# A change to a kernel

A Trainium2 kernel in raw Bass. Each change is traced through the code before it is run; then its result is given, and at the end why.

## The inputs

From the reference program:

~~~python
kernel_name = 'mk_vit_tower_cls_d1_tok_img512_r4_df463e'
~~~

The reference program's inputs, by name, type and shape:

~~~text
x: float32 [16, 1, 128, 128]
cls_tok: float32 [1, 1, 128]
L0_tok_W1_w: float32 [128, 256]
L0_tok_W1_b: float32 [128]
L0_tok_W1_sw: float32 [128, 256]
L0_tok_W1_sb: float32 [128]
L0_tok_W2_w: float32 [128, 256]
L0_tok_W2_b: float32 [128]
L0_tok_W2_sw: float32 [128, 256]
L0_tok_W2_sb: float32 [128]
L0_tok_W3_w: float32 [128, 128]
L0_tok_W3_b: float32 [128]
L0_tok_eps_in1: float32 [256]
L0_tok_eps_out1: float32 [128]
L0_tok_eps_in2: float32 [256]
L0_tok_eps_out2: float32 [128]
L0_attn_w_qkv: float32 [128, 384]
L0_attn_w_out: float32 [128, 128]
L0_attn_b_out: float32 [128]
L0_attn_norm_g: float32 [1, 8, 1, 1]
L0_attn_norm_b: float32 [1, 8, 1, 1]
L0_ffn_router_w: float32 [128, 8]
L0_ffn_w1: float32 [8, 128, 512]
L0_ffn_b1: float32 [8, 512]
L0_ffn_w2: float32 [8, 512, 128]
L0_ffn_b2: float32 [8, 128]
L0_ffn_gamma: float32 [8, 128]
L0_ffn_beta: float32 [8, 128]
~~~

## The kernel

This version passes the check below. Parts that the changes do not touch are left out, as marked.

~~~python
from contextlib import ExitStack
import numpy as np
import concourse.bass as bass
from concourse import mybir
F32 = mybir.dt.float32
F32R = mybir.dt.float32r
U32 = mybir.dt.uint32
ALU = mybir.AluOpType
ACT = mybir.ActivationFunctionType
AX = mybir.AxisListType
P = 128
IMAGES, SIDE, PATCH = 16, 128, 16
GRID = SIDE // PATCH
PATCHES = GRID * GRID
TOKENS = IMAGES * PATCHES
FEATURES = PATCH * PATCH
HALVES = FEATURES // P
TILES = TOKENS // P
CLS = TILES
BANK = 512
CHUNKS = TOKENS // BANK
CT = TILES // CHUNKS
HEADS, HD = 8, 16
HP = HEADS // 2
KEYS = PATCHES + 1
GROUPS = 4
GI = IMAGES // GROUPS
EXPERTS, HIDDEN = 8, 512
FT = HIDDEN // P
LN1_EPS, LN2_EPS, ATT_EPS, MOE_EPS = 1e-5, 1e-5, 1e-8, 1e-6
EXP_CAP = 16384.0
NOISE_COLS = [("w", 4 * P), ("sw", 4 * P), ("ei", 4), ("eo_row", 2 * P), ("eo_col", 2), ("b", 2), ("sb", 2)]
BODY_COLS = [("w3T", P), ("b3", P), ("pos", P), ("ident", P), ("cls", P), ("wq", P), ("wk", P), ("wv", P),
# ... lines 34 to 36 left out
def columns(spec):
    at, found = 0, {}
    for name, width in spec:
        found[name] = (at, at + width)
        at += width
    return found, at
NOISE_AT, NOISE_W = columns(NOISE_COLS)
BODY_AT, BODY_W = columns(BODY_COLS)
def vit_tower(nc, patches, noise, body, b1, w1b1, w2, gb2, out):
    ctx = ExitStack()
    with ctx:
        def sb(name, shape, dtype=F32):
            return ctx.enter_context(nc.sbuf_tensor(name, shape, dtype))
        def sem(name):
            return ctx.enter_context(nc.semaphore(name))
# ... lines 52 to 56 left out
        NFW = NF1 - NF0
# ... lines 58 to 65 left out
        S = sb("S", [P, GROUPS, HP, GI, KEYS])
        SQ = sb("SQ", [P, GROUPS, HP * GI * KEYS])
# ... lines 68 to 95 left out
        NS = GROUPS * HP * GI
# ... lines 97 to 103 left out
        bmask = sb("bmask", [P, HP, KEYS])
        oT = xT_oT[:, :].rearrange("p (a i r) -> p a i r", a=2, i=IMAGES)
        wout_par = sb("wout_par", [P, 2, P])
        acc = sb("acc", [P, TILES + 1, P])
        x2 = sb("x2", [P, TILES + 1, P])
        x2T = sb("x2T", [P, TOKENS])
        x2T_hi = sb("x2T_hi", [P, TOKENS], F32R)
        x2T_lo = sb("x2T_lo", [P, TOKENS], F32R)
        x2T_cls = sb("x2T_cls", [P, 1])
        b1_sb = sb("b1_sb", [EXPERTS, HIDDEN])
        x2T_each = sb("x2T_each", [P, EXPERTS, EXPERTS])
        cls_units_sb = sb("cls_units_sb", [EXPERTS, HIDDEN])
        cls_hid = sb("cls_hid", [P, FT, EXPERTS])
        cls_hid_each = sb("cls_hid_each", [P, FT, EXPERTS, EXPERTS])
# ... lines 118 to 134 left out
        sel = sb("sel", [P, 2, TILES + 1, EXPERTS])
        gate = sb("gate", [P, TILES + 1, EXPERTS])
        gateT = sb("gateT", [P, P])
        w1_all = sb("w1_all", [P, EXPERTS, HIDDEN + FT])
        w1_in = [sb(f"w1_in{b}", [P, HIDDEN + FT]) for b in range(2)]
        w2_all = sb("w2_all", [P, EXPERTS, FT, P])
        w1_hi = [sb(f"w1_hi{b}", [P, HIDDEN], F32R) for b in range(2)]
        w1_lo = [sb(f"w1_lo{b}", [P, HIDDEN], F32R) for b in range(2)]
        gb2_in = [sb(f"gb2_in{b}", [P, 2, P]) for b in range(2)]
        V_BANK = [4, 5, 6, 4]
        WARM = 16
        LN_TILES = [(CLS, CLS + 1), (0, CT), (CT, 2 * CT)]
        hid = [attnT[:, FT * c:FT * (c + 1), :] for c in range(CHUNKS)]
        S_flat = S[:, :, :, :, :].rearrange("p g h i k -> p (g h i k)")
        def over_S(n):
            return S_flat[:, n * BANK:(n + 1) * BANK].rearrange("p (t d) -> p t d", d=P)
# ... lines 151 to 161 left out
        ps = ctx.enter_context(nc.psum_tensor("ps", [P, 8, BANK], F32))
        def nz(name):
            a, b = NOISE_AT[name]
            return noise_sb[:, a:b]
        def bd(name, rows=P):
            a, b = BODY_AT[name]
            return body_sb[0:rows, a:b]
        def fz(name):
            a, b = NOISE_AT[name]
            return f_noise[:, a - NF0:b - NF0]
# ... lines 172 to 174 left out
        w1_in_loaded = [sem("w1_in_loaded0"), sem("w1_in_loaded1")]
# ... lines 176 to 191 left out
            sem("T_masked"), sem("squared"), sem("var_done"), sem("sd_done"), sem("rs_done"), sem("rg_done"))
        S_scaled, attn_done = sem("S_scaled"), sem("attn_done")
        sq_sum = sem("sq_sum")
        attnT_ps, attnT_done = sem("attnT_ps"), sem("attnT_done")
        o_ps, o_done, proj_ps, acc_done = sem("o_ps"), sem("o_done"), sem("proj_ps"), sem("acc_done")
        ln2_stats, ln2_ve, ln2_rstd, x2_done = sem("ln2_stats"), sem("ln2_ve"), sem("ln2_rstd"), sem("x2_done")
        x2T_ps, x2T_done, x2T_hi_done, x2T_lo_done = (
            sem("x2T_ps"), sem("x2T_done"), sem("x2T_hi_done"), sem("x2T_lo_done"))
        logits_ps, routing, exp_gate, gates_done = sem("logits_ps"), sem("routing"), sem("exp_gate"), sem("gates_done")
        w1_hi_done, w1_lo_done = sem("w1_hi_done"), sem("w1_lo_done")
        hid_ps, hid_done = sem("hid_ps"), sem("hid_done")
        b1_in = sem("b1_in")
        x2T_cls_done, x2T_each_done = sem("x2T_cls_done"), sem("x2T_each_done")
        cls_units_ps, cls_units_done, cls_hid_ps, cls_hid_done, cls_hid_each_done = (
            sem("cls_units_ps"), sem("cls_units_done"), sem("cls_hid_ps"), sem("cls_hid_done"),
            sem("cls_hid_each_done"))
        cls_y_ps, cls_row_done, cls_ve_done, cls_rs_done = (
            sem("cls_y_ps"), sem("cls_row_done"), sem("cls_ve_done"), sem("cls_rs_done"))
# ... lines 210 to 212 left out
        x2b_done, y_stats, y_parts, y_var, y_ve, y_rs, y_a, u_done, moe_acc = (
            sem("x2b_done"), sem("y_stats"), sem("y_parts"), sem("y_var"), sem("y_ve"), sem("y_rs"), sem("y_a"), sem("u_done"),
            sem("moe_acc"))
# ... lines 216 to 221 left out
        def _(sp):
            sp.dma_start(noise_sb[:, :], noise).then_inc(noise_in, 16)
            for c in range(CHUNKS):
                sp.dma_start(xT[:, c, :, :], patches[:, c, :, :]).then_inc(patches_in[c], 16)
            sp.dma_start(body_sb[:, :], body).then_inc(body_in, 16)
            sp.dma_start(b1_sb[:, :], b1).then_inc(b1_in, 16)
            sp.dma_start(w1_all[:, :, :], w1b1).then_inc(w1_loaded, 16)
            sp.dma_start(w2_all[:, :, :, :], w2).then_inc(w2_loaded, 16)
            def load_expert(e, b):
                sp.dma_start(w1_in[b][:, :], w1b1[:, bass.ds(e, 1), :].rearrange("p a n -> p (a n)")
                             ).then_inc(w1_in_loaded[b], 16)
                sp.dma_start(gb2_in[b][:, :, :], gb2[bass.ds(e, 1), :, :].to_broadcast([P, 2, P])
                             ).then_inc(gb2_loaded[b], 16)
            for b in range(2):
                load_expert(b, b)
            with sp.Fori(0, EXPERTS // 2 - 1) as it:
                for b in range(2):
                    sp.wait_ge(moe_acc, 2 * (2 * it + b + 1))
                    load_expert(2 * it + b + 2, b)
            sp.wait_ge(final_done, CHUNKS + 1)
            sp.dma_start(out[:, 0:1, :].rearrange("t r d -> r t d"),
                         acc[0:1, CLS:CLS + 1, :].to_broadcast([1, IMAGES, P])).then_inc(stored, 16)
            for c in range(CHUNKS):
                sp.wait_ge(*[(last_acc, 1), (moe_acc, 2 * EXPERTS - 1)][c])
                for b in range(2):
                    rows = acc[PATCHES * b:PATCHES * (b + 1), CT * c:CT * (c + 1), :]
                    dst = out[2 * CT * c + b:2 * CT * (c + 1):2, 1:KEYS, :].rearrange("t r d -> r t d")
                    sp.dma_start(dst, rows).then_inc(stored, 16)
            sp.wait_ge(stored, 16 * (2 * CHUNKS + 1))
        @block.gpsimd
        def _(pool):
            nc.gpsimd.memset(minus_half[:, :], -0.5).then_inc(pow_const, 1)
            pool.wait_ge(pow_const, 1)
            def ln_power(stats, ve_sem, out_sem, eps, n):
                a, b = LN_TILES[n]
                pool.wait_ge(stats, n + 1)
                nc.gpsimd.tensor_scalar(ve[:, a:b], mv[:, a:b, 1], eps, None, ALU.add).then_inc(ve_sem, 1)
                pool.wait_ge(ve_sem, n + 1)
                nc.gpsimd.tensor_tensor(rstd[:, a:b], ve[:, a:b], minus_half[:, a:b], ALU.pow).then_inc(out_sem, 1)
            ln_power(ln_stats, ln_ve, ln_rstd, LN1_EPS, 0)
            for c in range(CHUNKS):
                sl = slice(c * BANK, (c + 1) * BANK)
                pool.wait_ge(mish_dve, 3 * c + 2)
                pool.wait_ge(gate_read, c + 1)
                nc.gpsimd.tensor_tensor(gn_sb[:, sl], g_sb[:, sl], n_sb[:, sl], ALU.mult).then_inc(gn_done, 1)
                if c == 0:
                    pool.wait_ge(xn_done, 1)
                    ln_power(ln2_stats, ln2_ve, ln2_rstd, LN2_EPS, 0)
            for n in (1, 2):
                ln_power(ln_stats, ln_ve, ln_rstd, LN1_EPS, n)
            def centre_masked(g):
                pool.wait_ge(S_centred, g + 1)
                t = S[:, g, :, :, :].rearrange("p h i k -> p (h i) k")
                nc.gpsimd.tensor_tensor(t, t, bd("mask").unsqueeze(1).to_broadcast([P, HP * GI, KEYS]), ALU.mult
                                        ).then_inc(T_masked, 1)
            def scale(g):
                pool.wait_ge(rg_done, g + 1)
                t = S[:, g, :, :, :].rearrange("p h i k -> p (h i) k")
                r = rg[:, g * HP * GI:(g + 1) * HP * GI].unsqueeze(2).to_broadcast([P, HP * GI, KEYS])
                nc.gpsimd.tensor_tensor(t, t, r, ALU.mult).then_inc(S_scaled, 1)
            centre_masked(0)
            centre_masked(1)
            scale(0)
            pool.wait_ge(h_done, CHUNKS)
            pool.wait_ge(body_in, 16)
            nc.gpsimd.tensor_tensor(hb[:, 0:TILES, :], h[:, 0:TILES, :],
                                    bd("bout").unsqueeze(1).to_broadcast([P, TILES, P]), ALU.add
# ... lines 289 to 291 left out
                scale(g - 1)
            scale(GROUPS - 1)
            nc.gpsimd.tensor_tensor(beta_sel[0:E0, :, :], bd("beta_rep", E0).unsqueeze(1).to_broadcast([E0, TILES, P]),
                                    bd("sel", E0)[:, 0:TILES].unsqueeze(2).to_broadcast([E0, TILES, P]), ALU.mult
                                    ).then_inc(beta_sel_done, 1)
            ln_power(ln2_stats, ln2_ve, ln2_rstd, LN2_EPS, 1)
            def w1_low(e, b):
                pool.wait_ge(w1_hi_done, e + 1)
                nc.gpsimd.tensor_tensor(w1_lo[b][:, :], w1_in[b][:, 0:HIDDEN], w1_hi[b][:, :].bitcast(F32),
                                        ALU.subtract).then_inc(w1_lo_done, 1)
            def x2_low(c):
                sl = slice(c * BANK, (c + 1) * BANK)
                pool.wait_ge(x2T_hi_done, c + 1)
                nc.gpsimd.tensor_tensor(x2T_lo[:, sl], x2T[:, sl], x2T_hi[:, sl].bitcast(F32), ALU.subtract
                                        ).then_inc(x2T_lo_done, 1)
            pool.wait_ge(w1_in_loaded[0], 16)
            w1_low(0, 0)
            x2_low(0)
            ln_power(ln2_stats, ln2_ve, ln2_rstd, LN2_EPS, 2)
            x2_low(1)
            def expert(it, b, split_next, first=False, last=False):
                e = 2 * it + b
                pool.wait_ge(gb2_loaded[b], 16 * (it + 1))
                for c in range(CHUNKS):
                    if first:
                        pool.wait_ge(attnT_ps, IMAGES)
                        pool.wait_ge(x2_done, CT * (c + 1) + 1)
                    else:
                        pool.wait_ge(y_read, 2 * e + c - 1)
                    nc.gpsimd.tensor_tensor(x2b[c], x2[:, CT * c:CT * (c + 1), :],
                                            gb2_in[b][:, 1:2, :].to_broadcast([P, CT, P]), ALU.add
                                            ).then_inc(x2b_done, 1)
                if split_next:
                    w1_low(e + 1, 1 - b)
                if first:
                    pool.wait_ge(cls_ve_done, 1)
                    pool.wait_ge(w1_lo_done, 2)
                    nc.gpsimd.tensor_tensor(cls_rs[E0:E1, :], cls_ve[E0:E1, :], minus_half[E0:E1, 0:1], ALU.pow
                                            ).then_inc(cls_rs_done, 1)
                    pool.wait_ge(cls_rs_done, 1)
                for c in range(CHUNKS):
                    n = 2 * e + c + 1
                    pool.wait_ge(y_ve, n)
                    nc.gpsimd.tensor_tensor(yrs[c][:, :], yve[c][:, :], minus_half[:, 0:CT], ALU.pow
                                            ).then_inc(y_rs, 1)
                    pool.wait_ge(y_rs, n)
                    if first:
                        pool.wait_ge(gates_done, 1)
                    nc.gpsimd.tensor_tensor(ya[c][:, :].unsqueeze(2), yrs[c][:, :].unsqueeze(2),
                                            gate[:, CT * c:CT * (c + 1), bass.ds(e, 1)], ALU.mult).then_inc(y_a, 1)
                    if last and c == 0:
                        pool.wait_ge(last_scaled, 1)
                        pool.wait_ge(moe_acc, 2 * (EXPERTS - 1))
                        nc.gpsimd.tensor_tensor(acc[:, 0:CT, :], acc[:, 0:CT, :], u_scaled, ALU.add
                                                ).then_inc(last_acc, 1)
            expert(0, 0, True, first=True)
            expert(0, 1, True)
            with pool.Fori(1, EXPERTS // 2 - 1) as it:
                for b in range(2):
                    expert(it, b, True)
            expert(EXPERTS // 2 - 1, 0, True)
            expert(EXPERTS // 2 - 1, 1, False, last=True)
        @block.scalar
        def _(act):
            act.wait_ge(zeros_set, 2)
            nc.scalar.activation(table_scrap[:, 0:1], zeros[:, 0:1], ACT.Sqrt)
            act.wait_ge(noise_in, 16)
            nc.scalar.activation(f_sign[:, :], noise_sb[:, NF0:NF1], ACT.Sign).then_inc(f_parts, 1)
            act.wait_ge(f_abs_done, 1)
            nc.scalar.activation(f_root[:, :], f_abs[:, :], ACT.Sqrt).then_inc(f_parts, 1)
            nc.scalar.activation(table_scrap[:, 1:2], zeros[:, 0:1], ACT.Exp)
            def gate_parts(c):
                sl = slice(c * BANK, (c + 1) * BANK)
                act.wait_ge(gate_ps, c + 1)
                nc.scalar.activation(e_sb[:, sl], ps[:, 2 * c, :], ACT.Exp, bias=b_noisy[:, 0:1]).then_inc(exp_done, 1)
                nc.scalar.activation(g_sb[:, sl], ps[:, 2 * c, :], ACT.Identity, bias=b_noisy[:, 0:1]
                                     ).then_inc(gate_read, 1)
            act.wait_ge(b_done, 1)
            gate_parts(0)
            act.wait_ge(xnT_ps, 1)
            nc.scalar.copy(xnT[:, :, PATCHES:KEYS], ps[:, 7, 0:1].unsqueeze(1).to_broadcast([P, IMAGES, 1])
                           ).then_inc(xnT_done, 1)
            act.wait_ge(cls_ps, 1)
            nc.scalar.activation(v_cls_b[:, :], ps[:, 7, 2:3], ACT.Copy, scale=bd("b_col")).then_inc(cls_done, 1)
            nc.scalar.copy(kT[:, :, PATCHES:KEYS], ps[:, 7, 1:2].unsqueeze(1).to_broadcast([P, IMAGES, 1])
                           ).then_inc(cls_done, 1)
            gate_parts(1)
            act.wait_ge(x2T_ps, 1)
            nc.scalar.copy(x2T_cls[:, :], ps[:, 7, 3:4]).then_inc(x2T_cls_done, 1)
            def copy_norm(c):
                act.wait_ge(xnT_ps, c + 2)
                nc.scalar.copy(xnT[:, 8 * c:8 * (c + 1), 0:PATCHES],
                               ps[:, 6, :].rearrange("p (i r) -> p i r", r=PATCHES)).then_inc(xnT_done, 1)
            def copy_q(c):
                act.wait_ge(q_ps, c + 1)
                for a in range(2):
                    nc.scalar.activation(qTm[:, c * 8:(c + 1) * 8, a, :],
                                         ps[:, [2, 6][c], :].rearrange("p (i r) -> p i r", r=PATCHES), ACT.Copy,
                                         scale=bd("par_scaled")[:, a:a + 1]).then_inc(q_done, 1)
            def copy_k(c):
                act.wait_ge(k_ps, c + 1)
                nc.scalar.copy(kT[:, 8 * c:8 * (c + 1), 0:PATCHES],
                               ps[:, 4 + c, :].rearrange("p (i r) -> p i r", r=PATCHES)).then_inc(k_done, 1)
            def copy_v(g):
                act.wait_ge(v_ps, g + 1)
                nc.scalar.copy(v[:, g * GI:(g + 1) * GI, :],
                               ps[0:KEYS, V_BANK[g], :].rearrange("p (i d) -> p i d", d=P)).then_inc(v_done, 1)
            def square(g):
                act.wait_ge(T_masked, g + 1)
                nc.scalar.activation(SQ[:, g, :], S[:, g, :, :, :].rearrange("p h i k -> p (h i k)"), ACT.Square
                                     ).then_inc(squared, 1)
            def root(g):
                cols = slice(g * HP * GI, (g + 1) * HP * GI)
                act.wait_ge(var_done, g + 1)
                nc.scalar.activation(sd[:, cols], var[:, cols], ACT.Sqrt).then_inc(sd_done, 1)
            def copy_attnT(n):
                act.wait_ge(attnT_ps, n + 1)
                if n >= 8:
                    act.wait_ge(o_ps, (n - 8) // GI + 1)
                nc.scalar.copy(attnT[0:KEYS, n % 8, :], ps[0:KEYS, 4 + n % 2, :]).then_inc(attnT_done, 1)
            def copy_o(g):
                act.wait_ge(o_ps, g + 1)
                nc.scalar.copy(oT[:, :, g * GI:(g + 1) * GI, :].rearrange("p a i r -> p i a r"),
                               ps[:, 6 + g % 2, :].rearrange("p (i a r) -> p i a r", a=2, r=PATCHES)
                               ).then_inc(o_done, 1)
# ... lines 417 to 423 left out
            copy_v(0)
            root(0)
            copy_v(1)
            square(1)
            copy_v(2)
            copy_v(3)
            act.wait_ge(w1_in_loaded[0], 16)
            nc.scalar.copy(w1_hi[0][:, :], w1_in[0][:, 0:HIDDEN]).then_inc(w1_hi_done, 1)
            root(1)
            square(2)
            for i in range(GI):
                copy_attnT(i)
            copy_attnT(4)
            root(2)
# ... lines 438 to 451 left out
            copy_attnT(14)
            copy_attnT(15)
            def copy_norm2(c):
                sl = slice(c * BANK, (c + 1) * BANK)
                act.wait_ge(x2T_ps, c + 2)
                nc.scalar.copy(x2T[:, sl], ps[:, [2, 5][c], :]).then_inc(x2T_done, 1)
                act.wait_ge(x2T_done, c + 1)
                nc.scalar.copy(x2T_hi[:, sl], x2T[:, sl]).then_inc(x2T_hi_done, 1)
            def relu_units(it, b, c, first=False):
                e = 2 * it + b
                if not first:
                    act.wait_ge(y_ps, 2 * (e - 1) + c + 1)
                for f in range(FT):
                    act.wait_ge(hid_ps, (2 * e + c) * FT + f + 1)
                    nc.scalar.activation(hid[c][:, f, :], ps[:, f, :], ACT.Relu,
                                         bias=w1_in[b][:, HIDDEN + f:HIDDEN + f + 1]).then_inc(hid_done, 1)
            def split_w1(it, b):
                act.wait_ge(w1_in_loaded[b], 16 * (it + 1))
                nc.scalar.copy(w1_hi[b][:, :], w1_in[b][:, 0:HIDDEN]).then_inc(w1_hi_done, 1)
            def expert(it, b):
                e = 2 * it + b
                act.wait_ge(hid_ps, (2 * e - 2) * FT)
                split_w1(it, b)
                for c in range(CHUNKS):
                    relu_units(it, b, c)
            copy_o(3)
            copy_norm2(0)
            relu_units(0, 0, 0, True)
            copy_norm2(1)
            split_w1(0, 1)
            act.wait_ge(routing, 4)
            nc.scalar.activation(ex[:, :], dlt[:, :], ACT.Exp).then_inc(exp_gate, 1)
            relu_units(0, 0, 1, True)
            act.wait_ge(gateT_ps, 1)
            nc.scalar.copy(gateT[0:E1, :], ps[0:E1, 6, 0:P]).then_inc(gateT_done, 1)
            for c in range(CHUNKS):
                relu_units(0, 1, c)
            with act.Fori(1, EXPERTS // 2) as it:
                for b in range(2):
                    expert(it, b)
            act.wait_ge(y_a, 2 * EXPERTS - 1)
            act.wait_ge(u_done, 2 * EXPERTS - 1)
            for t in range(CT):
                last = nc.scalar.activation(u_scaled[:, t, :], u[0][:, t, :], ACT.Copy, scale=ya[0][:, t:t + 1])
            last.then_inc(last_scaled, 1)
        @block.vector
        def _(dve):
# ... lines 499 to 519 left out
            nc.vector.tensor_tensor(b_noisy[:, :], nz("sb"), fz("eo_col"), ALU.mult).then_inc(f_done, 1)
# ... lines 521 to 527 left out
            def stats(src, sem_done, n):
                a, b = LN_TILES[n]
                for t in range(a, b):
                    nc.vector.bn_stats(st[:, t, :], src[:, t, :]).then_inc(sem_done[0], 1)
                dve.wait_ge(sem_done[0], [1, CT + 1, 2 * CT + 1][n])
                for t in range(a, b):
                    last = nc.vector.bn_aggr(mv[:, t, :], st[:, t, :])
                last.then_inc(sem_done[1], 1)
            def normalise(dst, src, rstd_sem, out_sem, n):
                dve.wait_ge(rstd_sem, n + 1)
                for t in range(*LN_TILES[n]):
                    nc.vector.tensor_scalar(dst[:, t, :], src[:, t, :], mv[:, t, 0:1], rstd[:, t:t + 1],
                                            ALU.subtract, ALU.mult).then_inc(out_sem, 1)
            stats(h, (bn1_done, ln_stats), 0)
            Q = BANK // 4
# ... lines 543 to 545 left out
                def step(out, a, b_, n):
                    nc.vector.tensor_tensor(out, a, b_, ALU.mult).then_inc(recip_steps, 1)
                    dve.wait_ge(recip_steps, 7 * c + n)
# ... lines 549 to 562 left out
            def mish_start(c):
                sl = slice(c * BANK, (c + 1) * BANK)
                dve.wait_ge(exp_done, c + 1)
                nc.vector.tensor_scalar(e_sb[:, sl], e_sb[:, sl], EXP_CAP, None, ALU.min).then_inc(mish_dve, 1)
                dve.wait_ge(mish_dve, 3 * c + 1)
                nc.vector.scalar_tensor_tensor(out=n_sb[:, sl], in0=e_sb[:, sl], scalar=2.0, in1=e_sb[:, sl],
                                               op0=ALU.add, op1=ALU.mult).then_inc(mish_dve, 1)
                dve.wait_ge(mish_dve, 3 * c + 2)
                nc.vector.tensor_scalar(m_sb[:, sl], n_sb[:, sl], 2.0, None, ALU.add).then_inc(mish_dve, 1)
                dve.wait_ge(mish_dve, 3 * c + 3)
            def mish_end(c):
                sl = slice(c * BANK, (c + 1) * BANK)
                dve.wait_ge(gn_done, c + 1)
                nc.vector.tensor_tensor(gn_sb[:, sl], gn_sb[:, sl], r_sb[:, sl], ALU.mult).then_inc(gT_done, 1)
                dve.wait_ge(gT_done, 2 * c + 1)
                dve.wait_ge(inner_ps, c + 1)
                nc.vector.scalar_tensor_tensor(out=gT[:, sl], in0=ps[:, 2 * c + 1, :], scalar=b_noisy[:, 1:2],
                                               in1=gn_sb[:, sl], op0=ALU.add, op1=ALU.mult).then_inc(gT_done, 1)
            def embed(c):
                dve.wait_ge(h_ps, c + 1)
                nc.vector.tensor_tensor(h[:, CT * c:CT * (c + 1), :],
                                        ps[:, 4 + c, :].rearrange("p (t d) -> p t d", d=P),
                                        posb[:, :].unsqueeze(1).to_broadcast([P, CT, P]), ALU.add).then_inc(h_done, 1)
                dve.wait_ge(h_done, c + 1)
                stats(h, (bn1_done, ln_stats), c + 1)
            def copy_k(c):
                dve.wait_ge(k_ps, c + 1)
                nc.vector.tensor_copy(kT[:, 8 * c:8 * (c + 1), 0:PATCHES],
                                      ps[:, 4 + c, :].rearrange("p (i r) -> p i r", r=PATCHES)).then_inc(k_done, 1)
            GS = HP * GI
            def rows(g):
                return S[:, g, :, :, :].rearrange("p h i k -> p (h i) k")
            def centre(g):
# ... lines 596 to 602 left out
                cols = slice(g * GS, (g + 1) * GS)
                nc.vector.tensor_reduce(ssum[:, cols], rows(g), AX.X, ALU.add).then_inc(S_sum, 1)
                dve.wait_ge(S_sum, g + 1)
                nc.vector.tensor_scalar(mu[:, cols], ssum[:, cols], bd("inv_n"), None, ALU.mult).then_inc(mu_done, 1)
                dve.wait_ge(mu_done, g + 1)
                nc.vector.tensor_tensor(rows(g), rows(g), mu[:, cols].unsqueeze(2).to_broadcast([P, GS, KEYS]),
                                        ALU.subtract).then_inc(S_centred, 1)
            def variance(g):
                cols = slice(g * GS, (g + 1) * GS)
                dve.wait_ge(squared, g + 1)
                nc.vector.tensor_reduce(qsum[:, cols], SQ[:, g, :].rearrange("p (n k) -> p n k", k=KEYS),
                                        AX.X, ALU.add).then_inc(sq_sum, 1)
                dve.wait_ge(sq_sum, g + 1)
                nc.vector.tensor_scalar(var[:, cols], qsum[:, cols], bd("inv_n"), ATT_EPS, ALU.mult, ALU.add
                                        ).then_inc(var_done, 1)
            def gain(g):
                cols = slice(g * GS, (g + 1) * GS)
                dve.wait_ge(sd_done, g + 1)
                nc.vector.reciprocal(rs[:, cols], sd[:, cols]).then_inc(rs_done, 1)
                dve.wait_ge(rs_done, g + 1)
                nc.vector.tensor_tensor(
                    rg[:, cols].rearrange("p (h i) -> p h i", h=HP), rs[:, cols].rearrange("p (h i) -> p h i", h=HP),
                    bd("g_tab").unsqueeze(2).to_broadcast([P, HP, GI]), ALU.mult).then_inc(rg_done, 1)
            def add_bias(g):
                dve.wait_ge(S_scaled, g + 1)
                dve.wait_ge(consts_set, 8)
                nc.vector.tensor_tensor(S[:, g, :, :, :], S[:, g, :, :, :],
                                        bmask[:, :, :].unsqueeze(2).to_broadcast([P, HP, GI, KEYS]), ALU.add
                                        ).then_inc(attn_done, 1)
# ... lines 632 to 689 left out
            def cls_norm():
                dve.wait_ge(cls_y_ps, 1)
                nc.vector.tensor_tensor(cls_rows[E0:E1, :], ps[E0:E1, 7, 0:P], body_rows("b2_rows"), ALU.add
                                        ).then_inc(cls_row_done, 1)
                dve.wait_ge(cls_row_done, 1)
                nc.vector.bn_stats(cls_st[E0:E1, :], cls_rows[E0:E1, :]).then_inc(cls_row_done, 1)
                dve.wait_ge(cls_row_done, 2)
                nc.vector.bn_aggr(cls_mv[E0:E1, :], cls_st[E0:E1, :]).then_inc(cls_row_done, 1)
                dve.wait_ge(cls_row_done, 3)
                nc.vector.tensor_scalar(cls_ve[E0:E1, :], cls_mv[E0:E1, 1:2], MOE_EPS, None, ALU.add
                                        ).then_inc(cls_ve_done, 1)
            def cls_affine():
                dve.wait_ge(cls_rs_done, 1)
                nc.vector.tensor_scalar(cls_rows[E0:E1, :], cls_rows[E0:E1, :], cls_mv[E0:E1, 0:1], cls_rs[E0:E1, 0:1],
                                        ALU.subtract, ALU.mult).then_inc(cls_row_done, 1)
                dve.wait_ge(cls_row_done, 4)
                nc.vector.tensor_tensor(cls_rows[E0:E1, :], cls_rows[E0:E1, :], body_rows("gamma_rows"), ALU.mult
                                        ).then_inc(cls_row_done, 1)
                dve.wait_ge(cls_row_done, 5)
                nc.vector.tensor_tensor(cls_rows[E0:E1, :], cls_rows[E0:E1, :], body_rows("beta_rep"), ALU.add
                                        ).then_inc(cls_row_done, 1)
            def body_rows(name):
                return bd(name)[E0:E1, :]
# ... lines 713 to 756 left out
            def expert(it, b, last_expert=False):
                e = 2 * it + b
                dve.wait_ge(gb2_loaded[b], 16 * (it + 1))
                for c in range(CHUNKS):
                    n = 2 * e + c + 1
                    dve.wait_ge(y_ps, n)
                    dve.wait_ge(x2b_done, n)
                    nc.vector.tensor_tensor(y[c], ps[:, 4 + c, :].rearrange("p (t d) -> p t d", d=P), x2b[c], ALU.add
                                            ).then_inc(y_read, 1)
                    dve.wait_ge(y_read, n)
                    for t in range(CT):
                        last = nc.vector.bn_stats(yst[c][:, t, :], y[c][:, t, :])
                    last.then_inc(y_stats, 1)
                    dve.wait_ge(y_stats, n)
                    nc.vector.tensor_tensor(ymv[c][:, :, :], yst[c][:, :, 1:3], yst[c][:, :, 4:6], ALU.add
                                            ).then_inc(y_parts, 1)
                    nc.vector.tensor_tensor(yd[c][:, :], yst[c][:, :, 1], yst[c][:, :, 4], ALU.subtract
                                            ).then_inc(y_parts, 1)
                    dve.wait_ge(y_parts, 4 * n - 2)
                    nc.vector.tensor_scalar(ymean[c][:, :], ymv[c][:, :, 0], 0.5, None, ALU.mult
                                            ).then_inc(y_parts, 1)
                    nc.vector.scalar_tensor_tensor(out=yd[c][:, :], in0=yd[c][:, :], scalar=P / 4.0,
                                                   in1=yd[c][:, :], op0=ALU.mult, op1=ALU.mult
                                                   ).then_inc(y_parts, 1)
                    dve.wait_ge(y_parts, 4 * n)
                    nc.vector.tensor_tensor(yd[c][:, :], yd[c][:, :], ymv[c][:, :, 1], ALU.add
                                            ).then_inc(y_var, 1)
                    dve.wait_ge(y_var, n)
                    nc.vector.tensor_scalar(yve[c][:, :], yd[c][:, :], 1.0 / P, MOE_EPS, ALU.mult, ALU.add
                                            ).then_inc(y_ve, 1)
                    for t in range(CT):
                        last = nc.vector.scalar_tensor_tensor(
                            out=u[c][:, t, :], in0=y[c][:, t, :], scalar=ymean[c][:, t:t + 1],
                            in1=gb2_in[b][:, 0, :], op0=ALU.subtract, op1=ALU.mult)
                    last.then_inc(u_done, 1)
                    if last_expert and c == 0:
                        continue
                    dve.wait_ge(u_done, n)
                    dve.wait_ge(y_a, n)
                    for t in range(CT):
                        at = acc[:, CT * c + t, :]
                        last = nc.vector.scalar_tensor_tensor(out=at, in0=u[c][:, t, :], scalar=ya[c][:, t:t + 1],
                                                              in1=at, op0=ALU.mult, op1=ALU.add)
                    last.then_inc(moe_acc, 1)
# ... lines 801 to 820 left out
        def _(pe):
            mm = nc.tensor.matmul
            def project(c, k, done):
                for half in range(HALVES):
                    last = mm(ps[:, 2 * c + k, :], w_noisy[:, 2 * k + half, :], xT[:, c, half, :],
                              start=(half == 0), stop=(half == HALVES - 1))
                last.then_inc(done, 1)
# ... lines 828 to 846 left out
            def embed(c):
                pe.wait_ge(gT_done, 2 * (c + 1))
                for t in range(CT * c, CT * (c + 1)):
                    last = mm(ps[:, 4 + c, (t % CT) * P:(t % CT + 1) * P], gT[:, t * P:(t + 1) * P], bd("w3T"),
                              start=True, stop=True)
                last.then_inc(h_ps, 1)
            def cls_column():
                pe.wait_ge(x2_done, 1)
                nc.tensor.transpose(ps[:, 7, 3:4], x2[0:1, CLS, :], ident[0:1, 0:1]).then_inc(x2T_ps, 1)
            def cls_units(e0, e1):
                pe.wait_ge(x2T_each_done, 1)
                pe.wait_ge(w1_loaded, 16)
                for e in range(e0, e1):
                    last = mm(ps[0:EXPERTS, 7, :], x2T_each[:, e, :], w1_all[:, e, 0:HIDDEN],
                              start=(e == 0), stop=(e == EXPERTS - 1))
                if e1 == EXPERTS:
                    last.then_inc(cls_units_ps, 1)
            def cls_turn_units():
                pe.wait_ge(cls_units_done, 1)
                for f in range(FT):
                    last = nc.tensor.transpose(ps[:, 7, f * EXPERTS:(f + 1) * EXPERTS],
                                               cls_units_sb[:, f * P:(f + 1) * P], ident[0:EXPERTS, 0:EXPERTS])
                last.then_inc(cls_hid_ps, 1)
            def cls_outputs(e0, e1):
                pe.wait_ge(cls_hid_each_done, 1)
                pe.wait_ge(w2_loaded, 16)
                for e in range(e0, e1):
                    for f in range(FT):
                        mm(ps[E0:E1, 7, 0:P], cls_hid_each[:, f, e, :], w2_all[:, e, f, :],
                           start=(e == 0 and f == 0), stop=False)
                if e1 == EXPERTS:
                    mm(ps[E0:E1, 7, 0:P], ones_row[:, :], x2[0:1, CLS, :], start=False, stop=True
                       ).then_inc(cls_y_ps, 1)
            def turn_norm(c):
                for t in range(CT * c, CT * (c + 1)):
                    pe.wait_ge(xn_done, t + 2)
                    last = nc.tensor.transpose(ps[:, 6, (t % CT) * P:(t % CT + 1) * P], xn[:, t, :], ident)
                last.then_inc(xnT_ps, 1)
            def q_and_k(c):
                pe.wait_ge(xnT_done, c + 2)
                pe.wait_ge(gate_read, 2)
                pe.wait_ge(h_done, c + 1)
                cols = xnT[:, 8 * c:8 * (c + 1), 0:PATCHES]
                mm(ps[:, [2, 6][c], :], bd("wq"), cols, start=True, stop=True).then_inc(q_ps, 1)
                mm(ps[:, 4 + c, :], bd("wk"), cols, start=True, stop=True).then_inc(k_ps, 1)
            def scores(g):
                pe.wait_ge(q_done, 2 * (g // 2 + 1))
                pe.wait_ge(k_done, g // 2 + 1)
                if g > 0:
                    pe.wait_ge(S_masked, g)
                for i in range(GI):
                    n = GI * g + i
                    for h_ in range(HP):
                        rows = slice(32 * h_, 32 * (h_ + 1))
                        last = mm(ps[:, h_, i * KEYS:(i + 1) * KEYS], qTm[rows, n, :, :], kT[rows, n, :],
                                  start=True, stop=True)
                last.then_inc(scores_ps, 1)
            def values(g):
                pe.wait_ge(*[(k_done, 1), (k_done, 2), (q_done, 4), (v_done, 1)][g])
                for i in range(GI):
                    last = mm(ps[0:KEYS, V_BANK[g], i * P:(i + 1) * P], xnT[:, GI * g + i, :], bd("wv"),
                              start=True, stop=True)
                last.then_inc(v_ps, 1)
            def turn(n):
                g, i = n // GI, n % GI
                if i == 0:
                    pe.wait_ge(attn_done, g + 1)
                if n >= 2:
                    pe.wait_ge(attnT_done, n - 1)
                for h_ in range(HP):
                    last = nc.tensor.transpose(ps[0:KEYS, 4 + n % 2, h_ * P:(h_ + 1) * P], S[:, g, h_, i, :], ident)
                last.then_inc(attnT_ps, 1)
            def weigh(n):
                g, i = n // GI, n % GI
                pe.wait_ge(attnT_done, n + 1)
                if i == 0 and g >= 2:
                    pe.wait_ge(o_done, g - 1)
                for h_ in range(HP):
                    last = mm(ps[32 * h_:32 * (h_ + 1), 6 + g % 2, i * P:(i + 1) * P],
                              v[:, n, 32 * h_:32 * (h_ + 1)], attnT[0:KEYS, n % 8, h_ * P:(h_ + 1) * P],
                              start=True, stop=True)
                if i == GI - 1:
                    last.then_inc(o_ps, 1)
            def weigh_group(g):
                for n in range(GI * g, GI * (g + 1)):
                    turn(n)
                    if n >= 1:
                        weigh(n - 1)
# ... lines 935 to 958 left out
            def output(c):
                pe.wait_ge(o_done, 2 * (c + 1))
                pe.wait_ge(S_masked, GROUPS)
                for t in range(CT * c, CT * (c + 1)):
                    for a in range(2):
                        last = mm(ps[:, c, (t % CT) * P:(t % CT + 1) * P],
                                  oT[:, a, 2 * t:2 * t + 2, :].rearrange("p i r -> p (i r)"),
                                  wout_par[:, a, :], start=(a == 0), stop=(a == 1))
                last.then_inc(proj_ps, 1)
            def turn_norm2(c):
                for t in range(CT * c, CT * (c + 1)):
                    pe.wait_ge(x2_done, t + 2)
                    last = nc.tensor.transpose(ps[:, [2, 5][c], (t % CT) * P:(t % CT + 1) * P], x2[:, t, :], ident)
                last.then_inc(x2T_ps, 1)
            def route(c):
                pe.wait_ge(x2T_done, c + 1)
                for t in range(CT * c, CT * (c + 1)):
                    mm(ps[:, 6, t * EXPERTS:(t + 1) * EXPERTS], x2T[:, t * P:(t + 1) * P], bd("router"),
                       start=True, stop=True)
# ... lines 978 to 980 left out
            def first_product(it, b, c, early=False):
                e = 2 * it + b
                cols = slice(c * BANK, (c + 1) * BANK)
                for f in range(FT):
                    w = slice(f * P, (f + 1) * P)
                    if c > 0 or early:
                        pe.wait_ge(hid_done, (2 * e + c - 1) * FT + f + 1)
                    mm(ps[:, f, :], w1_hi[b][:, w], x2T_lo[:, cols], start=True, stop=False)
                    mm(ps[:, f, :], w1_lo[b][:, w], x2T_hi[:, cols], start=False, stop=False)
                    mm(ps[:, f, :], w1_hi[b][:, w], x2T_hi[:, cols], start=False, stop=True).then_inc(hid_ps, 1)
            def second_product(it, b, c, first=False, tiles=range(CT)):
                e = 2 * it + b
                pe.wait_ge(hid_done, (2 * e + c + 1) * FT)
                if not first:
                    pe.wait_ge(y_read, 2 * e + c - 1)
                for t in tiles:
                    for f in range(FT):
                        last = mm(ps[:, 4 + c, t * P:(t + 1) * P], hid[c][:, f, t * P:(t + 1) * P],
                                  w2_all[:, bass.ds(e, 1), f, :].rearrange("p a n -> p (a n)"),
                                  start=(f == 0), stop=(f == FT - 1))
                if tiles[-1] == CT - 1:
                    last.then_inc(y_ps, 1)
            def expert(it, b):
                pe.wait_ge(w1_lo_done, 2 * it + b + 1)
                for c in range(CHUNKS):
                    first_product(it, b, c)
                for c in range(CHUNKS):
                    second_product(it, b, c)
            turn_norm2(0)
            output(1)
            route(0)
            cls_outputs(0, EXPERTS)
            pe.wait_ge(w1_lo_done, 1)
            pe.wait_ge(x2T_lo_done, 1)
            pe.wait_ge(acc_done, CHUNKS + 1)
            first_product(0, 0, 0)
            turn_norm2(1)
            second_product(0, 0, 0, first=True, tiles=range(0, 2))
            route(1)
            mm(ps[0:1, 6, TILES * EXPERTS:(TILES + 1) * EXPERTS], x2T_cls[:, :], bd("router"),
               start=True, stop=True).then_inc(logits_ps, 1)
            def turn_gates():
                pe.wait_ge(gates_done, 1)
                nc.tensor.transpose(ps[0:E1, 6, 0:P], gate[:, :, :].rearrange("p t e -> p (t e)"), ident
                                    ).then_inc(gateT_ps, 1)
            second_product(0, 0, 0, first=True, tiles=range(2, CT))
            pe.wait_ge(x2T_lo_done, 2)
            first_product(0, 0, 1)
            turn_gates()
            pe.wait_ge(w1_lo_done, 2)
            first_product(0, 1, 0, early=True)
            pe.wait_ge(x2T_done, 2)
            second_product(0, 0, 1, first=True)
            pe.wait_ge(gateT_done, 1)
            pe.wait_ge(beta_sel_done, 1)
            pe.wait_ge(cls_row_done, 1)
            for c in range(CHUNKS):
                mm(ps[:, [7, 6][c], :], gateT[0:E0, :], beta_sel[0:E0, CT * c:CT * (c + 1), :].rearrange("p t d -> p (t d)"),
                   start=True, stop=True).then_inc(beta_ps, 1)
            first_product(0, 1, 1)
            for c in range(CHUNKS):
                second_product(0, 1, c)
            pe.wait_ge(final_done, 1)
            pe.wait_ge(cls_row_done, 6)
            mm(ps[0:1, 7, 0:P], gateT[E0:E1, 0:1], cls_rows[E0:E1, :], start=True, stop=True).then_inc(beta_ps, 1)
            with pe.Fori(1, EXPERTS // 2) as it:
                for b in range(2):
                    expert(it, b)
def constants():
# ... lines 1050 to 1058 left out
    return {"sel": sel.astype(f), "eye": np.tile(np.eye(EXPERTS, dtype=f).reshape(1, -1), (P, 1)), "pos": np.tile(pe, (2, 1)), "ident": np.eye(P, dtype=f), "mask": mask.astype(f),
            "inv_n": (1.0 / (row + 2.0))[:, None].astype(f), "par_scaled": (par * float(P) ** -0.5).astype(f),
            "par": par.astype(f), "iota": np.tile(np.arange(EXPERTS, dtype=f), (P, 1))}
def pack(spec, parts):
    cols = []
    for name, width in spec:
        a = parts[name]
        assert a.shape[1] == width and a.dtype == np.float32, name
        cols.append(np.concatenate([a, np.zeros((P - a.shape[0], width), np.float32)], 0))
    return np.ascontiguousarray(np.concatenate(cols, 1))
def kernel(**inputs):
# ... lines 1070 to 1072 left out
    def rows(vec):
        return np.broadcast_to(vec.reshape(1, -1), (P, vec.size))
    def by_feature(m):
        return m.T.reshape(HALVES, P, P).transpose(1, 0, 2).reshape(P, HALVES * P)
# ... lines 1077 to 1086 left out
    def head_table(vec):
        return np.repeat(vec.reshape(HP, 2).T, PATCHES, axis=0)
    body = pack(BODY_COLS, dict(
# ... lines 1090 to 1092 left out
        beta_rep=np.tile(a["L0_ffn_beta"], (TILES + 1, 1)), gamma_rows=np.tile(a["L0_ffn_gamma"], (TILES + 1, 1)),
        b2_rows=np.tile(a["L0_ffn_b2"], (TILES + 1, 1)),
# ... lines 1095 to 1106 left out
    args = [nc.dram_tensor(k, v.shape, mybir.dt.from_np(v.dtype), kind="ExternalInput").ap()
            for k, v in arrays.items()]
    out = nc.dram_tensor("out", (IMAGES, KEYS, P), F32, kind="ExternalOutput").ap()
# ... lines 1110 to 1113 left out
~~~

## The check

Each version is built for the chip and then run in the instruction-level simulator with its race detector on. The run must end, and the outputs must be finite and agree with the reference within bounds. A version can fail by a data race, a semaphore race, a deadlock, NaN or inf, wrong values, a read of memory that it has not written, or a refusal by the build. The simulator fills memory that was never written with NaN and refuses most reads of bytes that still belong to an earlier tile. The race detector takes semaphore waits and drains, with what follows from them, as order. Queue order serves between TensorE's matmuls and transposes, except in the row-tile case below; on another engine it does not order a compute instruction's write after an earlier compute instruction's read, whatever the distance. It also counts as data races, when nothing orders them, two engines on one PSUM bank and 32-partition quadrant, reads included; two matmuls from different row tiles of one tiling mode into one bank and quadrant; and two Pool instructions in which different Q7 cores both read or both write the same 16 partitions, the cores being counted from each operand's start partition. A wait on an engine's compute instruction covers its earlier compute instructions. Most reads of SBUF or PSUM bytes last written under another tensor's name are refused, padding included.

## Change 1, to the kernel above

~~~diff
--- before.py
+++ after.py
@@ -3,7 +3,6 @@
 import concourse.bass as bass
 from concourse import mybir
 F32 = mybir.dt.float32
-F32R = mybir.dt.float32r
 U32 = mybir.dt.uint32
 ALU = mybir.AluOpType
 ACT = mybir.ActivationFunctionType
@@ -107,8 +106,6 @@
         acc = sb("acc", [P, TILES + 1, P])
         x2 = sb("x2", [P, TILES + 1, P])
         x2T = sb("x2T", [P, TOKENS])
-        x2T_hi = sb("x2T_hi", [P, TOKENS], F32R)
-        x2T_lo = sb("x2T_lo", [P, TOKENS], F32R)
         x2T_cls = sb("x2T_cls", [P, 1])
         b1_sb = sb("b1_sb", [EXPERTS, HIDDEN])
         x2T_each = sb("x2T_each", [P, EXPERTS, EXPERTS])
@@ -138,8 +135,6 @@
         w1_all = sb("w1_all", [P, EXPERTS, HIDDEN + FT])
         w1_in = [sb(f"w1_in{b}", [P, HIDDEN + FT]) for b in range(2)]
         w2_all = sb("w2_all", [P, EXPERTS, FT, P])
-        w1_hi = [sb(f"w1_hi{b}", [P, HIDDEN], F32R) for b in range(2)]
-        w1_lo = [sb(f"w1_lo{b}", [P, HIDDEN], F32R) for b in range(2)]
         gb2_in = [sb(f"gb2_in{b}", [P, 2, P]) for b in range(2)]
         V_BANK = [4, 5, 6, 4]
         WARM = 16
@@ -195,10 +190,8 @@
         attnT_ps, attnT_done = sem("attnT_ps"), sem("attnT_done")
         o_ps, o_done, proj_ps, acc_done = sem("o_ps"), sem("o_done"), sem("proj_ps"), sem("acc_done")
         ln2_stats, ln2_ve, ln2_rstd, x2_done = sem("ln2_stats"), sem("ln2_ve"), sem("ln2_rstd"), sem("x2_done")
-        x2T_ps, x2T_done, x2T_hi_done, x2T_lo_done = (
-            sem("x2T_ps"), sem("x2T_done"), sem("x2T_hi_done"), sem("x2T_lo_done"))
+        x2T_ps, x2T_done = sem("x2T_ps"), sem("x2T_done")
         logits_ps, routing, exp_gate, gates_done = sem("logits_ps"), sem("routing"), sem("exp_gate"), sem("gates_done")
-        w1_hi_done, w1_lo_done = sem("w1_hi_done"), sem("w1_lo_done")
         hid_ps, hid_done = sem("hid_ps"), sem("hid_done")
         b1_in = sem("b1_in")
         x2T_cls_done, x2T_each_done = sem("x2T_cls_done"), sem("x2T_each_done")
@@ -295,21 +288,8 @@
                                     bd("sel", E0)[:, 0:TILES].unsqueeze(2).to_broadcast([E0, TILES, P]), ALU.mult
                                     ).then_inc(beta_sel_done, 1)
             ln_power(ln2_stats, ln2_ve, ln2_rstd, LN2_EPS, 1)
-            def w1_low(e, b):
-                pool.wait_ge(w1_hi_done, e + 1)
-                nc.gpsimd.tensor_tensor(w1_lo[b][:, :], w1_in[b][:, 0:HIDDEN], w1_hi[b][:, :].bitcast(F32),
-                                        ALU.subtract).then_inc(w1_lo_done, 1)
-            def x2_low(c):
-                sl = slice(c * BANK, (c + 1) * BANK)
-                pool.wait_ge(x2T_hi_done, c + 1)
-                nc.gpsimd.tensor_tensor(x2T_lo[:, sl], x2T[:, sl], x2T_hi[:, sl].bitcast(F32), ALU.subtract
-                                        ).then_inc(x2T_lo_done, 1)
-            pool.wait_ge(w1_in_loaded[0], 16)
-            w1_low(0, 0)
-            x2_low(0)
             ln_power(ln2_stats, ln2_ve, ln2_rstd, LN2_EPS, 2)
-            x2_low(1)
-            def expert(it, b, split_next, first=False, last=False):
+            def expert(it, b, first=False, last=False):
                 e = 2 * it + b
                 pool.wait_ge(gb2_loaded[b], 16 * (it + 1))
                 for c in range(CHUNKS):
@@ -321,11 +301,9 @@
                     nc.gpsimd.tensor_tensor(x2b[c], x2[:, CT * c:CT * (c + 1), :],
                                             gb2_in[b][:, 1:2, :].to_broadcast([P, CT, P]), ALU.add
                                             ).then_inc(x2b_done, 1)
-                if split_next:
-                    w1_low(e + 1, 1 - b)
                 if first:
                     pool.wait_ge(cls_ve_done, 1)
-                    pool.wait_ge(w1_lo_done, 2)
+                    pool.wait_ge(x2b_done, 2)
                     nc.gpsimd.tensor_tensor(cls_rs[E0:E1, :], cls_ve[E0:E1, :], minus_half[E0:E1, 0:1], ALU.pow
                                             ).then_inc(cls_rs_done, 1)
                     pool.wait_ge(cls_rs_done, 1)
@@ -344,13 +322,13 @@
                         pool.wait_ge(moe_acc, 2 * (EXPERTS - 1))
                         nc.gpsimd.tensor_tensor(acc[:, 0:CT, :], acc[:, 0:CT, :], u_scaled, ALU.add
                                                 ).then_inc(last_acc, 1)
-            expert(0, 0, True, first=True)
-            expert(0, 1, True)
+            expert(0, 0, first=True)
+            expert(0, 1)
             with pool.Fori(1, EXPERTS // 2 - 1) as it:
                 for b in range(2):
-                    expert(it, b, True)
-            expert(EXPERTS // 2 - 1, 0, True)
-            expert(EXPERTS // 2 - 1, 1, False, last=True)
+                    expert(it, b)
+            expert(EXPERTS // 2 - 1, 0)
+            expert(EXPERTS // 2 - 1, 1, last=True)
         @block.scalar
         def _(act):
             act.wait_ge(zeros_set, 2)
@@ -427,8 +405,6 @@
             square(1)
             copy_v(2)
             copy_v(3)
-            act.wait_ge(w1_in_loaded[0], 16)
-            nc.scalar.copy(w1_hi[0][:, :], w1_in[0][:, 0:HIDDEN]).then_inc(w1_hi_done, 1)
             root(1)
             square(2)
             for i in range(GI):
@@ -455,8 +431,6 @@
                 sl = slice(c * BANK, (c + 1) * BANK)
                 act.wait_ge(x2T_ps, c + 2)
                 nc.scalar.copy(x2T[:, sl], ps[:, [2, 5][c], :]).then_inc(x2T_done, 1)
-                act.wait_ge(x2T_done, c + 1)
-                nc.scalar.copy(x2T_hi[:, sl], x2T[:, sl]).then_inc(x2T_hi_done, 1)
             def relu_units(it, b, c, first=False):
                 e = 2 * it + b
                 if not first:
@@ -465,20 +439,16 @@
                     act.wait_ge(hid_ps, (2 * e + c) * FT + f + 1)
                     nc.scalar.activation(hid[c][:, f, :], ps[:, f, :], ACT.Relu,
                                          bias=w1_in[b][:, HIDDEN + f:HIDDEN + f + 1]).then_inc(hid_done, 1)
-            def split_w1(it, b):
+            def expert(it, b):
                 act.wait_ge(w1_in_loaded[b], 16 * (it + 1))
-                nc.scalar.copy(w1_hi[b][:, :], w1_in[b][:, 0:HIDDEN]).then_inc(w1_hi_done, 1)
-            def expert(it, b):
-                e = 2 * it + b
-                act.wait_ge(hid_ps, (2 * e - 2) * FT)
-                split_w1(it, b)
                 for c in range(CHUNKS):
                     relu_units(it, b, c)
             copy_o(3)
             copy_norm2(0)
+            act.wait_ge(w1_in_loaded[0], 16)
+            act.wait_ge(w1_in_loaded[1], 16)
             relu_units(0, 0, 0, True)
             copy_norm2(1)
-            split_w1(0, 1)
             act.wait_ge(routing, 4)
             nc.scalar.activation(ex[:, :], dlt[:, :], ACT.Exp).then_inc(exp_gate, 1)
             relu_units(0, 0, 1, True)
@@ -985,9 +955,7 @@
                     w = slice(f * P, (f + 1) * P)
                     if c > 0 or early:
                         pe.wait_ge(hid_done, (2 * e + c - 1) * FT + f + 1)
-                    mm(ps[:, f, :], w1_hi[b][:, w], x2T_lo[:, cols], start=True, stop=False)
-                    mm(ps[:, f, :], w1_lo[b][:, w], x2T_hi[:, cols], start=False, stop=False)
-                    mm(ps[:, f, :], w1_hi[b][:, w], x2T_hi[:, cols], start=False, stop=True).then_inc(hid_ps, 1)
+                    mm(ps[:, f, :], w1_in[b][:, w], x2T[:, cols], start=True, stop=True).then_inc(hid_ps, 1)
             def second_product(it, b, c, first=False, tiles=range(CT)):
                 e = 2 * it + b
                 pe.wait_ge(hid_done, (2 * e + c + 1) * FT)
@@ -1001,7 +969,7 @@
                 if tiles[-1] == CT - 1:
                     last.then_inc(y_ps, 1)
             def expert(it, b):
-                pe.wait_ge(w1_lo_done, 2 * it + b + 1)
+                pe.wait_ge(w1_in_loaded[b], 16 * (it + 1))
                 for c in range(CHUNKS):
                     first_product(it, b, c)
                 for c in range(CHUNKS):
@@ -1010,8 +978,7 @@
             output(1)
             route(0)
             cls_outputs(0, EXPERTS)
-            pe.wait_ge(w1_lo_done, 1)
-            pe.wait_ge(x2T_lo_done, 1)
+            pe.wait_ge(w1_in_loaded[0], 16)
             pe.wait_ge(acc_done, CHUNKS + 1)
             first_product(0, 0, 0)
             turn_norm2(1)
@@ -1024,12 +991,11 @@
                 nc.tensor.transpose(ps[0:E1, 6, 0:P], gate[:, :, :].rearrange("p t e -> p (t e)"), ident
                                     ).then_inc(gateT_ps, 1)
             second_product(0, 0, 0, first=True, tiles=range(2, CT))
-            pe.wait_ge(x2T_lo_done, 2)
+            pe.wait_ge(x2T_done, 2)
             first_product(0, 0, 1)
             turn_gates()
-            pe.wait_ge(w1_lo_done, 2)
+            pe.wait_ge(w1_in_loaded[1], 16)
             first_product(0, 1, 0, early=True)
-            pe.wait_ge(x2T_done, 2)
             second_product(0, 0, 1, first=True)
             pe.wait_ge(gateT_done, 1)
             pe.wait_ge(beta_sel_done, 1)
~~~

### Trace

Step 1. Hunks in order.
- `F32R` name removed.
- `x2T_hi`, `x2T_lo`, `w1_hi`, `w1_lo` buffers removed; SBUF use only shrinks.
- Semaphores `x2T_hi_done`, `x2T_lo_done`, `w1_hi_done`, `w1_lo_done` removed.
- Pool: `w1_low`, `x2_low` and their waits removed; `expert` loses `split_next`; the wait before `cls_rs` becomes `pool.wait_ge(x2b_done, 2)`.
- ACT: the `w1_hi` copies, `x2T_hi` copies and `split_w1` removed, with the wait `hid_ps >= (2e-2)*FT`; `expert` waits on `w1_in_loaded[b]`; both `w1_in_loaded` waits are placed before `relu_units(0, 0, 0, True)`.
- PE: three matmuls become one on `w1_in[b]` and `x2T`; waits move to `w1_in_loaded` and `x2T_done`.

Step 2. Are the new operands legal? `w1_in[b][:, w]` is fp32 [128,128], `x2T[:, cols]` is fp32 [128,512], and the output is `ps[:, f, :]`, 512 fp32, one bank. The Trainium skill's PSUM page limits a matmul output to one 2 KiB bank, which this fills exactly. The printed `cls_units` runs the same dtypes with 512 moving columns from `w1_all`. `start=True, stop=True` makes each product its own group, so no stale accumulation remains. `w` ends at 512, short of the bias columns 512..515. Legal, and numerically no coarser than the split.

Step 3. Is `x2T` written before PE reads it? The first half is written by `nc.scalar.copy(x2T[:, sl], ...)` with `x2T_done` 1. Before `first_product(0,0,0)` PE runs `route(0)`, which has `pe.wait_ge(x2T_done, c + 1)` = 1. For chunk 1, `route(1)` waits for 2, and `pe.wait_ge(x2T_done, 2)` also stands before `first_product(0, 0, 1)`. Later products follow these on the same queue. `x2T` is never rewritten.

Step 4. Is `w1_in` loaded before each read?
- e=0: `pe.wait_ge(w1_in_loaded[0], 16)` precedes `first_product(0,0,0)`.
- e=1: `pe.wait_ge(w1_in_loaded[1], 16)` precedes `first_product(0,1,0)`; `first_product(0,1,1)` comes after it.
- Loop it=1: expert 2 waits `w1_in_loaded[0] >= 32`; it=2, b=1: expert 5 waits `[1] >= 48`; it=3: expert 7 waits `[1] >= 64`. SP loads each buffer four times: once up front, then three trips of Fori(0,3). Totals reach 64 on both.
- ACT biases: both initial waits precede every expert 0 and 1 relu; the loop waits carry the same numbers.
All reads are covered.

Step 5. Can SP reload `w1_in[b]` while PE still reads it? PE is a new reader of a DMA target. SP waits `moe_acc >= 2*(2*it+b+1)`, that is 2(e+1) for expert e. e=0: 2, reached by the DVE increment for n=2, after `dve.wait_ge(y_ps, 2)`. That `y_ps` comes from the last matmul of `second_product(0,0,1)`, issued after both first products of expert 0, and matmuls complete in program order. e=1: `moe_acc` 4 needs `y_ps` 4, after both first products of expert 1. e=5, the last replaced: 12 needs `y_ps` 12. ACT's bias reads end with `hid_done`, which `second_product` waits for in full, `(2e+c+1)*FT`. So the reload comes after every reader, PE included.

Step 6. Could a `w1_in_loaded` wait be met by mixed increments? The DMA page warns of two DMAs in flight on one semaphore. The second load of buffer 0 is issued only after `moe_acc` 2, which requires PE to have passed its wait for 16 and ACT to have done its relus behind the same wait. At most one load per semaphore is in flight, and each wait precedes the next increment. Clean.

Step 7. PSUM banks 0..3 in the first product. For `first_product(0,0,0)`: banks 0 and 1 held projections, covered by `acc_done >= CHUNKS + 1`; bank 2 held `turn_norm2(0)`, read by the ACT copy under `x2T_done` 1; bank 3 held scores, covered by `S_masked >= GROUPS` in `output`. Chunk 1 waits `hid_done` f+1; `first_product(0,1,0,early)` waits 4+f+1; `first_product(0,1,1)` waits 8+f+1. In the loop, c=0 of expert e has no own wait, but `second_product(e-1, c=1)` waited `hid_done >= 2e*FT`, so the banks are read. Bank 5: ACT's copy of norm chunk 1 must finish before `second_product(0,0,1)`; the moved `x2T_done` 2 is earlier on the queue and still serves.

Step 8. What did ACT's removed `hid_ps` wait protect? The overwrite of `w1_hi[b]`, which is gone. Relu writes to `hid` (in `attnT`) keep their waits: `y_ps >= 2(e-1)+c+1` for the previous second product; expert 0 follows `hid_ps`, whose PE instruction is after all `weigh` reads of `attnT`. Bank reads keep `hid_ps >= (2e+c)*FT+f+1`. Removing the `x2T_hi` copy leaves `copy_norm2` with one instruction and nothing on ACT reading `x2T`.

Step 9. Pool: `cls_rs` starts at partition E0, whereas its neighbours start at 0, so different Q7 cores touch the same partitions. Formerly `w1_lo_done` 2 ordered it behind `w1_low(1,1)`. Now the preceding Pool instruction is the chunk 1 `x2b` add, the second `x2b_done`. The wait for 2 names exactly that one and covers the earlier ones. `cls_rs_done` then holds the following pow. The count is made by expert 0 alone before that point: 2, no later increment possible yet.

Step 10. Other Pool order lost with the low parts. `ln_power(ln2...,2)` rewrites `ve` and `rstd` of the second chunk, read in the first norm by Pool and DVE. `ln2_stats` 3 is a DVE increment issued after DVE's own `ln_rstd` 3 wait and normalisation, so both reads are covered. `x2b` for expert 0 retains `attnT_ps >= 16` and `x2_done`; expert 1 waits `y_read >= 2e+c-1` = 1 and 2. `yrs` of the next expert waits `y_ve` n+2, after DVE waited `y_a` n. Where `x2b` lies is in omitted lines, but those waits cover PE's transposes of `S` and earlier DVE work.

Step 11. Deadlock? ACT's new waits for both loads depend only on SP's unconditional first loads. Pool's `x2b_done` waits on itself, already issued. PE expert 2 needs `moe_acc` 2 from DVE expert 0, whose inputs PE issued long before; expert 3 needs `moe_acc` 4, from expert 1, issued before the loop. Expert 4 needs `moe_acc` 6 from expert 2, already complete on PE by then. No cycle appears.

Step 12. Leftover names: no printed line after the change uses a removed buffer or semaphore. Uses of `F32R` in omitted lines cannot be judged.

Step 13. Weighing. The riskiest new access is PE reading `w1_in[b]` directly while SP refills it; the chain matmul, `y_ps`, DVE, `moe_acc`, `sp.wait_ge(moe_acc, 2 * (2 * it + b + 1))` closes it. The second riskiest, `cls_rs` on Pool, is closed by `pool.wait_ge(x2b_done, 2)`. No fault was found; a pass is forecast.

Verdict before the run: it passes the check (chance of passing: 93 in 100).

### Result

The version passed the check. It also gave the right result on a Trainium2 chip.

## Why change 1 passed

A near version failed with a data race:

~~~text
RaceCondition: Serialization hazard (Pool instruction with Q7 core 4 reading SBUF partitions 64-79 then Pool instruction with Q7 core 0 reading SBUF partitions 64-79): the earlier instruction is Pool instruction #32 and engine Pool is only synchronized with Pool instructions through #30 when the current instruction issues; two Q7 cores both reading, or both writing, the same 16 SBUF partitions at the same time can corrupt data and hang the Pool engine (seen on trn2 hardware). Make the Pool engine wait for the earlier instruction's completion before it issues the current one.
Earlier instruction:
[cut]
~~~

From that version to this one:

~~~diff
--- before.py
+++ after.py
@@ -304,4 +304,5 @@
                 if first:
                     pool.wait_ge(cls_ve_done, 1)
+                    pool.wait_ge(x2b_done, 2)
                     nc.gpsimd.tensor_tensor(cls_rs[E0:E1, :], cls_ve[E0:E1, :], minus_half[E0:E1, 0:1], ALU.pow
                                             ).then_inc(cls_rs_done, 1)
~~~

The place most easily broken is Pool's `cls_rs` instruction. It starts at partition E0, while the `x2b` adds before it start at 0. Counted from the operand's start partition, different Q7 cores then touch the same 16 partitions.

In the kernel before, `pool.wait_ge(w1_lo_done, 2)` stood there. `w1_low(e + 1, 1 - b)` was the Pool instruction issued just before `cls_rs`, so the wait covered it and both `x2b` adds. The change removes that producer and its semaphore. `pool.wait_ge(x2b_done, 2)` replaces the wait: the second `x2b_done` increment is the chunk 1 add, now the last Pool instruction before `cls_rs`.

The near version differs by that one line. Its message has core 4, then core 0, reading partitions 64-79, with Pool instruction #32 not waited for (synchronised only through #30). The pair is likely an `x2b` add and `cls_rs`; the printed part does not name them. The deciding rule, a completion wait between such Pool instructions, comes from the message.

The other risk, SP refilling `w1_in[b]` under PE's new direct reads, is closed by `sp.wait_ge(moe_acc, 2 * (2 * it + b + 1))`: `moe_acc` follows `y_ps`, issued after both first products of that expert.

The trace in hindsight. The forecast was right. Step 9 decided it: it found the differing start partitions and matched the count of 2 to the chunk 1 add; the near version's race confirms it. Step 5 closes the refill of `w1_in`: 2 for expert 0, 4 for expert 1, 12 for expert 5.

Step 7 holds in "In the loop, c=0 of expert e has no own wait": `if c > 0 or early` does skip it for c=0, `first_product(0,1,0)`'s early wait is outside the loop, and the cover named, `hid_done >= 2e*FT` from `second_product(e-1, c=1)`, recounts as (2(e-1)+2)*FT = 2e*FT.

Step 10 leaned on left-out lines for where `x2b` lies, and step 12 for `F32R`; the pass settles both for the simulator.

To carry over. When a change removes a Pool instruction and its semaphore, check whether a wait on it also kept apart Pool instructions whose operands start at different partitions, and that the replacement wait counts the last Pool instruction now in front.
